# Mamba, causal attention and mixture-of-experts layer with a final layer norm

A Trainium2 kernel in Tile, and a series of changes to it. Each change is traced through the code, then its result is given.

The kernel carries four batches of 256 tokens through a Mamba block, causal attention, top-4 routing over 16 experts with a shared expert, and a final layer norm. Python generators yield pieces of work, and `weave` and literal step strings fix how these pieces interleave; inside `tc.manual_schedule` that order holds on the compute engines. Matmul results go to eight PSUM banks that pools with one to three slots share, and `bank` rotates through a list of free ones. Blocks 0 to 7 run before `tc.If`, blocks 40 to 46 inside it, and blocks 8 to 39 after it. Semaphores are derived from the reads and writes of each tile, and a tile takes its slot at its first write and keeps it until its last reader.

## The inputs

The reference program's inputs, by name, type and shape:

~~~text
L0_attn_x: float32 [4, 256, 256]
L0_attn_W_in: float32 [1024, 256]
L0_attn_conv_w: float32 [512, 4]
L0_attn_conv_b: float32 [512]
L0_attn_W_x: float32 [160, 512]
L0_attn_W_dt: float32 [512, 128]
L0_attn_b_dt: float32 [512]
L0_attn_A_log: float32 [512, 16]
L0_attn_Dp: float32 [512]
L0_attn_W_out: float32 [256, 512]
L0_ffn_positions: int32 [2, 128]
L0_ffn_ln1_w: float32 [256]
L0_ffn_ln2_w: float32 [256]
L0_ffn_q_w: float32 [3072, 256]
L0_ffn_kv_w: float32 [4160, 256]
L0_ffn_o_w: float32 [256, 2048]
L0_ffn_gate_w: float32 [16, 256]
L0_ffn_w1: float32 [16, 352, 256]
L0_ffn_w2: float32 [16, 256, 176]
L0_ffn_sh_gu_w: float32 [704, 256]
L0_ffn_sh_down_w: float32 [256, 352]
~~~

## The kernel

This version passes the check below. Parts that the changes do not touch are left out, as marked.

~~~python
from contextlib import ExitStack
from itertools import chain
import concourse.bass as bass
import concourse.tile as tile
from concourse import mybir
from concourse.bass import ds, ts
from concourse.masks import make_causal_mask, make_identity
from concourse._compat import with_exitstack
F32 = mybir.dt.float32
I32 = mybir.dt.int32
AF = mybir.ActivationFunctionType
ALU = mybir.AluOpType
AX = mybir.AxisListType
PSUM = bass.MemoryType.PSUM
DRAM = bass.MemoryType.DRAM
P = 128
B, S, D = 4, 256, 256
T = B * S
NT = T // P
HT = T // 512
KD = D // P
DI = 512
NC = DI // P
NS = 16
DC = 4
BY_PE = (1,)
NH = 16
HG = 4
HD = 128
QHD = 192
NE, FI, TOPK = 16, 176, 4
SHI = 352
NRC = NE * FI // P
NSC = (SHI + P - 1) // P
NCH = NRC + NSC
LN_EPS, RMS_EPS = 1e-5, 1e-6
CAP = T
NB = (T * TOPK) // P + NE - 1
NB_ALL = (T * TOPK) // P + NE // 2
NB_EARLY = 8
assert NB_EARLY * P <= (B - 1) * S * TOPK - NE * (P - 1) + P - 1
PLANNED = [range(0, NB_EARLY), range(NB_EARLY, 2 * NB_EARLY), range(2 * NB_EARLY, NB_ALL), range(NB_ALL, NB)]
ROW = D + 2 * NE
FAR = 8191
NEG = -1e30
# ... lines 46 to 64 left out
):
    nc = tc.nc
    TB = S // P
    NP = NC // 2
    scale = QHD**-0.5
    const = ctx.enter_context(tc.tile_pool(name="const", bufs=1))
    state = ctx.enter_context(tc.tile_pool(name="state", bufs=1))
    small = ctx.enter_context(tc.tile_pool(name="small", bufs=3))
    dram = ctx.enter_context(tc.tile_pool(name="dram", bufs=1, space=DRAM))
    x1 = [state.tile([P, TB, D], F32, name=f"x1_{b}") for b in range(B)]
    rows = dram.tile([NE * CAP + P, ROW], F32, name="rows")
    results = [dram.tile([T, D], F32, name=f"results{i}") for i in range(2)]
    bc_dram = [dram.tile([2, NS, S], F32, name=f"bc_dram{b}") for b in range(B)]
    chan_sb = const.tile([P, NC, DC + 3 + NS], F32, name="chan_sb")
# ... lines 79 to 82 left out
    a_neg = const.tile([P, NC, NS], F32, name="a_neg")
    norms_sb = const.tile([P, 2, KD], F32, name="norms_sb")
    gate_sb = const.tile([P, KD, NE], F32, name="gate_sb")
    ident = const.tile([P, P], F32, name="ident")
    mask = const.tile([P, 3 * P], F32, name="mask")
    upper = const.tile([P, P], F32, name="upper")
    ones = const.tile([P, P], F32, name="ones")
    zeros = const.tile([P, ROW], F32, name="zeros")
    ranks = const.tile([P, TB, TOPK], F32, name="ranks")
    starts = const.tile([P, NE], F32, name="starts")
    dest = const.tile([P, NT], F32, name="dest")
    total = const.tile([P, NE], F32, name="total")
    minus_half = const.tile([P, NT], F32, name="minus_half")
    eps = const.tile([P, 1], F32, name="eps")
    sh_up = const.tile([P, NSC, 2, KD, P], F32, name="sh_up")
    sh_down = const.tile([P, NSC, D], F32, name="sh_down")
    w_o_sb = const.tile([P, NH, D], F32, name="w_o_sb")
    qk_in = ctx.enter_context(tc.tile_pool(name="qk_in", bufs=3))
    v_in = ctx.enter_context(tc.tile_pool(name="v_in", bufs=2))
    a_x = ctx.enter_context(tc.tile_pool(name="a_x", bufs=2))
    a_x2 = ctx.enter_context(tc.tile_pool(name="a_x2", bufs=2))
    a_qk = ctx.enter_context(tc.tile_pool(name="a_qk", bufs=3))
    a_v = ctx.enter_context(tc.tile_pool(name="a_v", bufs=2))
    a_p = ctx.enter_context(tc.tile_pool(name="a_p", bufs=3))
    a_xn = ctx.enter_context(tc.tile_pool(name="a_xn", bufs=2))
    r_tmp = ctx.enter_context(tc.tile_pool(name="r_tmp", bufs=1))
    a_at = ctx.enter_context(tc.tile_pool(name="a_at", bufs=10))
    r_xs = ctx.enter_context(tc.tile_pool(name="r_xs", bufs=2))
    e_w = ctx.enter_context(tc.tile_pool(name="e_w", bufs=NSC + 1))
    e_tmp = ctx.enter_context(tc.tile_pool(name="e_tmp", bufs=2))
    pq_ps = ctx.enter_context(tc.tile_pool(name="pq_ps", bufs=1, space=PSUM))
    px_ps = ctx.enter_context(tc.tile_pool(name="px_ps", bufs=1, space=PSUM))
    sc_ps = ctx.enter_context(tc.tile_pool(name="sc_ps", bufs=1, space=PSUM))
    pt_ps = ctx.enter_context(tc.tile_pool(name="pt_ps", bufs=1, space=PSUM))
    acc_ps = ctx.enter_context(tc.tile_pool(name="acc_ps", bufs=1, space=PSUM))
    gu_ps = None
    psum = ExitStack()
    da_ps = psum.enter_context(tc.tile_pool(name="da_ps", bufs=1, space=PSUM))
    h_ps = psum.enter_context(tc.tile_pool(name="h_ps", bufs=1, space=PSUM))
    mamba = ExitStack()
    m_w = mamba.enter_context(tc.tile_pool(name="m_w", bufs=1))
    m_x = mamba.enter_context(tc.tile_pool(name="m_x", bufs=2))
    m_keep = mamba.enter_context(tc.tile_pool(name="m_keep", bufs=1))
    m_two = mamba.enter_context(tc.tile_pool(name="m_two", bufs=2))
    m_tmp = mamba.enter_context(tc.tile_pool(name="m_tmp", bufs=4))
    m_bc = mamba.enter_context(tc.tile_pool(name="m_bc", bufs=2))
    m_s = mamba.enter_context(tc.tile_pool(name="m_s", bufs=3))
    m_hc = mamba.enter_context(tc.tile_pool(name="m_hc", bufs=2))
    w_in_sb = m_w.tile([P, 2 * NC, KD, P], F32, name="w_in_sb")
    w_x_sb = m_w.tile([P, NC, P + 2 * NS], F32, name="w_x_sb")
    w_dt_sb = m_w.tile([P, NC, P], F32, name="w_dt_sb")
    w_out_sb = m_w.tile([P, NC, D], F32, name="w_out_sb")
    taps = m_w.tile([P, NC, DC, P], F32, name="taps")
    xts = {}
    def load_x(b):
        xt = m_x.tile([P, KD, S], F32, tag="xt", name=f"xt{b}")
        nc.sync.dma_start(xt, x_t[:, :, ds(b * S, S)])
        xts[b] = xt
# ... lines 141 to 154 left out
    das = [da_ps.tile([P, 2, S], F32, name=f"da{i}") for i in range(2)]
# ... lines 156 to 180 left out
    def bank(shape, name):
        banks.append(banks.pop(0))
        return banks[-1][0].tile(shape, F32, tag=banks[-1][1], name=name)
    def transposed(srcs, which, dst, name):
        yield PE, 2 * P
        pt = bank([P, KD, S], f"tr{name}")
        for i, xn in enumerate(srcs):
            for k in range(KD):
                nc.tensor.transpose(pt[:, k, ts(i, P)], xn[:, ts(k, P)], ident)
        yield DVE, 2 * (S + OP)
        for k in range(KD):
            nc.vector.tensor_scalar_mul(dst[:, k, :], pt[:, k, :], norms_sb[:, which, k : k + 1])
    xnTs, p_os, x2s, x_nats, xns_of, xss, slots, soft = {}, {}, {}, {}, {}, {}, {}, {}
    OP, TINY = 60, 120
    PE, ACT, DVE, POOL, LATER = "PE", "ACT", "DVE", "POOL", "LATER"
    LOGS = "LOGS"
    xcs, zss, deltas, us, ys, bcs = {}, {}, {}, {}, {}, {}
    def pair(pool, tag, b):
        return [pool.tile([P, 2, S], F32, tag=f"{tag}{p}", name=f"{tag}{b}_{p}") for p in range(NP)]
    def project(b, m, pt=None):
# ... lines 201 to 207 left out
        return pt
    def tap(acc, pt, p, j):
        for k in range(DC - 1):
            o = DC - 1 - k
# ... lines 212 to 214 left out
    def last_tap(b, p, pt):
        acc = m_tmp.tile([P, 2, S], F32, tag="t", name=f"acc{b}_{p}")
# ... lines 217 to 220 left out
    def first_front():
# ... lines 222 to 226 left out
        dt, bc = sc_ps.tile([P, 2 * S], F32, tag="sc", name="dt"), pt_ps.tile([2 * NS, S], F32, tag="pt", name="bc")
        def warm(n):
            for _ in range(n):
                nc.tensor.matmul(dt[:, S:], zeros[:, 0:P], zeros[:, 0:S], start=True, stop=True)
        warm(8)
        pts = [project(0, 2 * p) for p in range(NP)]
        pzs = [project(0, NC), project(0, NC + 2, h_ps.tile([P, 2, S], F32, tag="h", name="z0_1"))]
# ... lines 234 to 248 left out
        dt_sb = m_keep.tile([P, S], F32, tag="dt_sb", name="dt_sb0")
        nc.scalar.copy(dt_sb, dt[:, 0:S])
        bc_sb = m_keep.tile([2 * NS, S], F32, tag="bc_sb", name="bc_sb0")
# ... lines 252 to 256 left out
        es, ws = ([m_tmp.tile([P, 2, S], F32, tag="t", name=f"{x}0_{p}") for p in range(NP)] for x in "ew")
# ... lines 258 to 261 left out
        for p in range(NP):
            for j in range(2):
                nc.scalar.activation(es[p][:, j, :], pts[p][:, j, :], AF.Abs, bias=b_dt(2 * p + j))
            nc.scalar.activation(es[p], es[p], AF.Exp, scale=-1.0)
            for j in range(2):
                nc.vector.tensor_scalar(
                    delta[p][:, j, :], pts[p][:, j, :], b_dt(2 * p + j), 0.0, ALU.add, ALU.max
                )
            nc.vector.tensor_scalar(ws[p], es[p], 1.0, -1.0, ALU.add, ALU.add)
            (nc.gpsimd if p else nc.vector).tensor_tensor(ws[p], es[p], ws[p], ALU.subtract)
            if p == 0:
                nc.vector.tensor_tensor(delta[p], delta[p], ws[p], ALU.add)
        for p in range(NP):
            nc.scalar.activation(pts[p], es[p], AF.Ln, bias=1.0)
        for p in range(NP):
            if p:
                nc.vector.tensor_tensor(delta[p], delta[p], ws[p], ALU.add)
            nc.vector.tensor_tensor(delta[p], delta[p], pts[p], ALU.add)
            nc.vector.tensor_tensor(u[p], delta[p], xc[p], ALU.mult)
            units[0][p].decay()
            units[0][p].feed()
        y_ps = [
            pool.tile([P, 2 * S], F32, tag=tag, name=f"y_ps{p}")
            for p, (pool, tag) in enumerate(((sc_ps, "sc"), (pt_ps, "pt")))
        ]
        for p in range(NP):
# ... lines 288 to 292 left out
    def turned_taps():
        for c in range(NC):
            for k in range(DC):
                nc.gpsimd.tensor_scalar(taps[:, c, k, :], ident, conv_w(c, k), None, ALU.mult)
    def conv_by_pe(b):
        xc = xcs[b] = pair(m_two, "xc", b)
        for p in range(NP):
# ... lines 300 to 302 left out
            xp = m_tmp.tile([P, 2, S], F32, tag="t", name=f"xp{b}_{p}")
# ... lines 304 to 314 left out
            acc = m_tmp.tile([P, 2, S], F32, tag="t", name=f"acc{b}_{p}")
# ... lines 316 to 320 left out
    def conv_steps(b):
        if b in BY_PE:
            return conv_by_pe(b)
        return conv_by_dve(b)
# ... lines 325 to 338 left out
    def delta_steps(b):
# ... lines 340 to 350 left out
        bc_sb = m_keep.tile([2 * NS, S], F32, tag="bc_sb", name=f"bc_sb{b}")
        nc.vector.tensor_copy(bc_sb, pt[0 : 2 * NS, 1, :])
        nc.sync.dma_start(bc_dram[b].rearrange("q n t -> (q n) t"), bc_sb)
        dt_sb = m_keep.tile([P, S], F32, tag="dt_sb", name=f"dt_sb{b}")
        nc.scalar.copy(dt_sb, pt[:, 0, :])
        delta = deltas[b] = pair(m_two, "de", b)
        es = [m_tmp.tile([P, 2, S], F32, tag="t", name=f"e{b}_{p}") for p in range(NP)]
# ... lines 358 to 369 left out
    def soft_steps(b):
# ... lines 371 to 378 left out
        for p in range(NP):
            yield DVE, 2 * S + OP
            w = m_tmp.tile([P, 2, S], F32, tag="t", name=f"w{b}_{p}")
            nc.vector.tensor_scalar(w, es[p], 1.0, -1.0, ALU.add, ALU.add)
            yield ACT, 2 * S
            nc.gpsimd.tensor_tensor(w, es[p], w, ALU.subtract)
            ws.append(w)
            for j in range(2):
                nc.scalar.mul(y[p][:, j, :], xc[p][:, j, :], d_skip(2 * p + j))
        yield LOGS, 10 * S
        for p in range(NP):
            nc.scalar.activation(es[p], es[p], AF.Ln, bias=1.0)
        for p in range(NP):
            yield POOL, 0
            nc.gpsimd.tensor_tensor(es[p], es[p], ws[p], ALU.add)
        for p in range(NP):
            yield DVE, 2 * S + OP
            nc.vector.tensor_tensor(delta[p], delta[p], es[p], ALU.add)
            yield POOL, 0
            nc.gpsimd.tensor_tensor(u[p], delta[p], xc[p], ALU.mult)
# ... lines 399 to 408 left out
    def next_x(b):
        x_nats[b] = m_keep.tile([P, TB, D], F32, tag="xn", name=f"x_nat{b}")
# ... lines 411 to 414 left out
    class Unit:
        NB = 2
# ... lines 417 to 420 left out
        def load(self):
            b, n = self.b, self.n
            if n % self.NB == 0 and self.p == 0:
                bc = bcs[b, n // self.NB] = m_bc.tile([P, 2, self.NB, S], F32, tag="bc", name=f"bc{b}_{n}")
                for q in range(2):
                    nc.sync.dma_start(bc[:, q], bc_dram[b][q, n : n + self.NB, :].partition_broadcast(P))
        def of_bc(self, q):
            bc = bcs[self.b, self.n // self.NB]
            return bc[:, q, self.n % self.NB, :].unsqueeze(1).to_broadcast([P, 2, S])
        def decay(self):
            for j in range(2):
                nc.scalar.activation(
                    das[self.p][:, j, 1:],
                    deltas[self.b][self.p][:, j, 1:],
                    AF.Exp,
                    scale=a_neg[:, 2 * self.p + j, self.n : self.n + 1],
                )
        def feed(self):
            self.dbx = m_s.tile([P, 2, S], F32, tag="dbx", name=f"dbx{self.id}")
            nc.gpsimd.tensor_tensor(self.dbx, us[self.b][self.p], self.of_bc(0), ALU.mult)
        def scan(self):
            if self.on_pool:
                self.h = m_hc.tile([P, 2, S], F32, tag="hc", name=f"hc{self.id}")
            else:
                self.h = h_ps.tile([P, 2, S], F32, tag="h", name=f"h{self.id}")
            flat = lambda t: t.rearrange("p b s -> p (b s)")
            nc.vector.tensor_tensor_scan(flat(self.h), flat(das[self.p]), flat(self.dbx), 0.0, ALU.mult, ALU.add)
        def weigh(self):
            if self.on_pool:
                self.hc = self.h
            else:
                self.hc = m_hc.tile([P, 2, S], F32, tag="hc", name=f"hc{self.id}")
            (nc.gpsimd if self.on_pool else nc.vector).tensor_tensor(self.hc, self.h, self.of_bc(1), ALU.mult)
        def add(self):
            if self.y_ps is None:
                y = ys[self.b][self.p]
                nc.gpsimd.tensor_tensor(y, y, self.hc, ALU.add)
            else:
                nc.tensor.matmul(
                    self.y_ps[self.p],
                    ident,
                    self.hc.rearrange("p b s -> p (b s)"),
                    start=False,
                    stop=(self.n == NS - 1),
                )
    def end_steps(b, y_ps=None):
        yield POOL, 0
        y, zs = ys.pop(b), zss.pop(b)
        for p in range(NP):
            if y_ps is None:
                nc.gpsimd.tensor_tensor(y[p], y[p], zs[p], ALU.mult)
            else:
                nc.vector.tensor_tensor(y[p], y_ps[p].rearrange("p (b s) -> p b s", b=2), zs[p], ALU.mult)
        for i in range(TB):
            yield PE, 4 * D
            if i == 0:
                pt = bank([P, TB, D], f"p_out{b}")
            for c in range(NC):
                nc.tensor.matmul(
                    pt[:, i, :], y[c // 2][:, c % 2, ts(i, P)], w_out_sb[:, c, :], start=(c == 0), stop=(c == NC - 1)
                )
        yield DVE, 2 * D + OP
        nc.vector.tensor_tensor(pt, pt, x_nats.pop(b), ALU.add)
        yield DVE, 2 * D + 4 * TINY
        mv = small.tile([P, TB, 2], F32, tag="mv", name=f"mv{b}")
        for i in range(TB):
            st = small.tile([P, 6], F32, tag="st", name=f"st{b}_{i}")
            nc.vector.bn_stats(st, pt[:, i, :])
            nc.vector.bn_aggr(mv[:, i, :], st)
        yield POOL, 0
        rstd = small.tile([P, 2 * TB], F32, tag="rstd", name=f"rstd{b}")
        nc.gpsimd.tensor_scalar(rstd[:, 0:TB], mv[:, :, 1], 1.0 + RMS_EPS, RMS_EPS * LN_EPS, ALU.mult, ALU.add)
        nc.gpsimd.tensor_scalar(rstd[:, TB:], mv[:, :, 1], LN_EPS, None, ALU.add)
        nc.gpsimd.tensor_tensor(rstd, rstd, minus_half[:, 0 : 2 * TB], ALU.pow)
        yield DVE, 2 * (D + OP)
        xns = xns_of[b] = [a_xn.tile([P, D], F32, tag="xn", name=f"xn{b}_{i}") for i in range(TB)]
        for i in range(TB):
            nc.vector.tensor_scalar(xns[i], pt[:, i, :], mv[:, i, 0:1], rstd[:, i : i + 1], ALU.subtract, ALU.mult)
        yield DVE, 2 * (D + OP)
        for i in range(TB):
            nc.vector.tensor_scalar(
                x1[b][:, i, :], pt[:, i, :], mv[:, i, 0:1], rstd[:, TB + i : TB + i + 1], ALU.subtract, ALU.mult
            )
    def first_end(y_ps):
        y, zs, x_nat = ys.pop(0), zss.pop(0), x_nats.pop(0)
        pt = acc_ps.tile([P, TB, D], F32, tag="acc", name="p_out0")
        def weigh(p):
            nc.vector.tensor_tensor(y[p], y_ps[p].rearrange("p (b s) -> p b s", b=2), zs[p], ALU.mult)
        def half(p):
            for i in range(TB):
                for j in range(2):
                    c = 2 * p + j
                    nc.tensor.matmul(
                        pt[:, i, :], y[p][:, j, ts(i, P)], w_out_sb[:, c, :], start=False, stop=(i == TB - 1 and c == NC - 1)
                    )
        nc.tensor.matmul(
            pt.rearrange("p i d -> p (i d)"), ident, x_nat.rearrange("p i d -> p (i d)"), start=True, stop=False
        )
        yield
        weigh(0)
        yield
        half(0)
        weigh(1)
        half(1)
        yield
        mv = small.tile([P, TB, 2], F32, tag="mv", name="mv0")
        for i in range(TB):
            st = small.tile([P, 6], F32, tag="st", name=f"st0_{i}")
            nc.vector.bn_stats(st, pt[:, i, :])
            nc.vector.bn_aggr(mv[:, i, :], st)
        rstd = small.tile([P, 2 * TB], F32, tag="rstd", name="rstd0")
        nc.gpsimd.tensor_scalar(rstd[:, 0:TB], mv[:, :, 1], 1.0 + RMS_EPS, RMS_EPS * LN_EPS, ALU.mult, ALU.add)
        nc.gpsimd.tensor_scalar(rstd[:, TB:], mv[:, :, 1], LN_EPS, None, ALU.add)
        nc.gpsimd.tensor_tensor(rstd, rstd, minus_half[:, 0 : 2 * TB], ALU.pow)
        yield
        xns = [a_xn.tile([P, D], F32, tag="xn", name=f"xn0_{i}") for i in range(TB)]
        for i in range(TB):
            nc.vector.tensor_scalar(xns[i], pt[:, i, :], mv[:, i, 0:1], rstd[:, i : i + 1], ALU.subtract, ALU.mult)
        xnTs[0] = a_x.tile([P, KD, S], F32, tag="xnT", name="xnT0")
        turned = transposed(xns, 0, xnTs[0], "a0")
        next(turned)
        next(turned)
        for i in range(TB):
            nc.vector.tensor_scalar(
                x1[0][:, i, :], pt[:, i, :], mv[:, i, 0:1], rstd[:, TB + i : TB + i + 1], ALU.subtract, ALU.mult
            )
        drain(turned)
        yield
    def turn_steps(b):
        xnTs[b] = a_x.tile([P, KD, S], F32, tag="xnT", name=f"xnT{b}")
        yield from transposed(xns_of.pop(b), 0, xnTs[b], f"a{b}")
    parts = (slice(0, P), slice(P, 3 * P))
    wqks, wvs, vs = {}, {}, {}
    def load_v(b, g):
        wvs[b, g] = v_in.tile([P, KD * HG * HD], F32, tag="wv", name=f"wv{b}_{g}")
        nc.sync.dma_start(wvs[b, g], w_qkv[g][:, 2, :])
    class Values:
        def __init__(self, b, g, i):
            self.b, self.g, self.i = b, g, i
            if i == 0:
                vs[b, g] = a_v.tile([P, TB, HG * HD], F32, tag="v", name=f"v{b}_{g}")
            self.pt = pq_ps.tile([P, HG * HD], F32, tag="pq", name=f"pv{b}_{g}_{i}")
# ... lines 563 to 575 left out
    class Head:
        def __init__(self, b, hd):
            self.b, self.hd, self.id = b, hd, f"{b}_{hd}"
        def load(self):
            g, hh = divmod(self.hd, HG)
            self.w = qk_in.tile([P, 2, KD, HD], F32, tag="wqk", name=f"wqk{self.id}")
            nc.sync.dma_start(self.w.rearrange("p j k d -> p j (k d)"), w_qkv[g][:, 0:2, ts(hh, KD * HD)])
        def qk(self):
            self.pq = pq_ps.tile([P, 2, S], F32, tag="pq", name=f"pqk{self.id}")
# ... lines 585 to 589 left out
        def keep_qk(self):
            self.qk_sb = a_qk.tile([P, 2, S], F32, tag="qk", name=f"qk{self.id}")
            nc.scalar.copy(self.qk_sb, self.pq)
# ... lines 593 to 596 left out
        def least(self):
            self.pr = a_p.tile([P, 3 * P], F32, tag="pr", name=f"pr{self.id}")
            self.mx = small.tile([P, 2], F32, tag="mx", name=f"mx{self.id}")
# ... lines 600 to 610 left out
        def exps(self):
            self.sm = small.tile([P, 2], F32, tag="sm", name=f"sm{self.id}")
# ... lines 613 to 621 left out
        def parts_of_one(self):
            nc.vector.reciprocal(self.sm, self.sm)
        def norm(self):
            for j, cols in enumerate(parts):
                nc.scalar.mul(self.pr[:, cols], self.pr[:, cols], self.sm[:, j : j + 1])
        def turn(self):
            self.pt = pt_ps.tile([P, 3 * P], F32, tag="pt", name=f"pt{self.id}")
            for j in range(3):
                nc.tensor.transpose(self.pt[:, ts(j, P)], self.pr[:, ts(j, P)], ident)
        def keep_turned(self, engine):
            self.pT = a_p.tile([P, 3 * P], F32, tag="pT", name=f"pT{self.id}")
            (nc.scalar.copy if engine == "ACT" else nc.vector.tensor_copy)(self.pT, self.pt)
        def values(self):
            v, hh = vs[self.b, self.hd // HG], self.hd % HG
            self.av = pt_ps.tile([P, S], F32, tag="pt", name=f"av{self.id}")
            nc.tensor.matmul(self.av, v[:, 0, ts(hh, HD)], self.pT[:, 0:S], start=True, stop=False)
            nc.tensor.matmul(self.av[:, P:], v[:, 1, ts(hh, HD)], self.pT[:, S:], start=False, stop=True)
        def keep_values(self):
            self.at = a_at.tile([P, S], F32, tag="at", name=f"at{self.id}")
            nc.scalar.copy(self.at, self.av)
    heads = [Head(b, hd) for b in range(B) for hd in range(NH)]
    def out_steps(b, slot):
        for hd in range(NH):
# ... lines 645 to 647 left out
            if hd == 0:
                pt = p_os[b] = acc_ps.tile([P, TB, D], F32, tag="acc", name=f"p_o{b}")
# ... lines 650 to 659 left out
    def norm_steps(b):
        yield ACT, 2 * S
        pt = p_os.pop(b)
        ss = small.tile([P, TB], F32, tag="ss", name=f"ss{b}")
        xs = xss[b] = r_xs.tile([P, TB, ROW], F32, tag="xs", name=f"xs{b}")
# ... lines 665 to 667 left out
        rs = small.tile([P, TB], F32, tag="rs", name=f"rs2_{b}")
# ... lines 669 to 682 left out
    def keep(slot):
        while kept and kept[0][0] <= slot:
            b = kept.pop(0)[1]
            nc.sync.dma_start(results[0].rearrange("(p q) d -> p q d", p=P)[:, ts(b, TB), :], x1[b])
    def route_steps(b):
# ... lines 688 to 690 left out
        x2 = x2s[b] = a_x2.tile([P, KD, S], F32, tag="x2T", name=f"x2T{b}")
# ... lines 692 to 700 left out
        mx = small.tile([P, TB, 1], F32, tag="r_mx", name=f"r_mx{b}")
        nc.vector.tensor_reduce(mx, lg, AX.X, ALU.max)
        pe = small.tile([P, TB, NE + 8 - TOPK], F32, tag="r_pe", name=f"r_pe{b}")
# ... lines 704 to 708 left out
        top = small.tile([P, TB, 8], F32, tag="r_top", name=f"r_top{b}")
        rest = small.tile([P, TB, NE + 8 - TOPK], F32, tag="r_rest", name=f"r_rest{b}")
# ... lines 711 to 715 left out
        sel = small.tile([P, TB, NE], F32, tag="r_sel", name=f"r_sel{b}")
# ... lines 717 to 725 left out
        cs = small.tile([P, TB, NE], F32, tag="r_cs", name=f"r_cs{b}")
# ... lines 727 to 740 left out
        rsm = small.tile([P, TB, 1], F32, tag="r_sm", name=f"r_sm{b}")
# ... lines 742 to 747 left out
        oh = r_tmp.tile(full, F32, tag="r_oh", name=f"r_oh{b}")
# ... lines 749 to 753 left out
        slot = small.tile([P, TB, TOPK], I32, tag="r_slot", name=f"r_slot{b}")
# ... lines 755 to 780 left out
    def shared_steps(b):
        acts = []
        def chunk(c):
            yield PE, 4 * S
            x2 = x2s[b]
            if b == B - 1 and c == NSC - 1:
                gu = sc_bank.rearrange("p (j s) -> p j s", j=2)
            else:
                gu = bank([P, 2, S], f"gus{b}_{c}")
            for j in range(2):
                for k in range(KD):
                    nc.tensor.matmul(
                        gu[:, j, :], sh_up[:, c, j, k, :], x2[:, k, :], start=(k == 0), stop=(k == KD - 1)
                    )
            yield ACT, S
            th = e_tmp.tile([P, S], F32, tag="th", name=f"ths{b}_{c}")
            nc.scalar.activation(th, gu[:, 0, :], AF.Tanh, scale=0.5)
            yield DVE, 2 * (S + OP)
            nc.vector.scalar_tensor_tensor(th, th, 1.0, gu[:, 0, :], ALU.add, ALU.mult)
            if b in LATE:
                if c == 0:
                    late_sb = v_in.tile([P, KD * HG * HD], F32, tag="wv", name=f"late{b}")
                    late[b] = [late_sb[:, ts(i, S)] for i in range(NSC)]
                act = late[b][c]
            else:
                act = e_w.tile([P, S], F32, tag="act", name=f"acts{b}_{c}")
            nc.vector.scalar_tensor_tensor(act, th, 0.5, gu[:, 1, :], ALU.mult, ALU.mult)
            acts.append(act)
        def total():
            for i in range(TB):
                yield PE, 3 * D
                if i == 0:
                    acc = bank([P, TB, D], f"acc_s{b}")
                for c in range(NSC):
                    nc.tensor.matmul(
                        acc[:, i, :], acts[c][:, ts(i, P)], sh_down[:, c, :], start=(c == 0), stop=(c == NSC - 1)
                    )
            yield DVE, 2 * D + OP
            nc.vector.tensor_tensor(x1[b], x1[b], acc, ALU.add)
            kept.append((now + 2, b))
        return [*(chunk(c) for c in range(NSC)), *([] if b in LATE else [total()])]
# ... lines 822 to 843 left out
    def plan_steps(early):
# ... lines 845 to 848 left out
        nb8 = b_c.tile([P, NE, T // P], F32, tag="nb8", name=f"nb8_{early}")
# ... lines 850 to 855 left out
        nb = small.tile([P, NE], F32, tag="p_nb", name=f"nb{early}")
        nc.vector.tensor_reduce(nb, nb8, AX.X, ALU.add)
        cum = small.tile([P, 1 + NE], F32, tag="p_cum", name=f"cum{early}")
# ... lines 859 to 861 left out
        else:
            left = small.tile([P, NE], F32, tag="p_left", name="left")
# ... lines 864 to 867 left out
        for g in PLANNED[0:1] if early else PLANNED[1:]:
# ... lines 869 to 876 left out
            x = small.tile([P, n_of], F32, tag=f"p_x{s}", name=f"p_x{s}")
            nc.vector.tensor_reduce(x, seen[:, :, 1:], AX.X, ALU.add)
            nc.vector.tensor_scalar(expert_at[s], x, float(NE - 1), None, ALU.min)
            if early:
                at = b_c.tile(full, F32, name="p_at")
            else:
                at = a_v.tile([P, TB, HG * HD], F32, tag="v", name=f"p_at{s}").rearrange("p i d -> p (i d)")
# ... lines 884 to 915 left out
    def load_block(s):
        row = registers("r", s, mybir.EngineType.SP)
        if s < NB_ALL:
            xb = b_x.tile([P, ROW], F32, tag="xb", name=f"xb{s}")
        else:
            xb = r_xs.tile([P, TB, ROW], F32, tag="xs", name=f"xb{s}")[:, 0, :]
        nc.sync.dma_start(xb, rows[ds(row, P), :])
        xbs[s] = xb
    def places(s):
        t = small.tile([P, 2, NE], F32, tag="b_t", name=f"b_t{s}")
# ... lines 926 to 931 left out
        pool, tag = (b_d, "b") if s < NB_ALL else (small, "x")
        dw = pool.tile([P, 2], F32, tag=f"{tag}_dw", name=f"b_dw{s}")
        nc.vector.tensor_reduce(dw, t, AX.X, ALU.add)
        to = pool.tile([P, 1], I32, tag=f"{tag}_to", name=f"b_to{s}")
        nc.vector.tensor_scalar(to, dw[:, 0:1], -1.0, float(FAR), ALU.mult, ALU.add)
        dws[s] = (dw, to)
    def gate_up(s):
        xb = xbs[s]
        pt = pt_ps.tile([P, KD, P], F32, tag="pt", name=f"xbt{s}")
        for k in range(KD):
            nc.tensor.transpose(pt[:, k, :], xb[:, ts(k, P)], ident)
        xT = b_t.tile([P, KD, P], F32, tag="t", name=f"xT{s}")
        nc.vector.tensor_tensor(xT, pt, norms_sb[:, 1, :].unsqueeze(2).to_broadcast([P, KD, P]), ALU.mult)
        yield
        x = registers("x", s, mybir.EngineType.PE)
        x_of[s] = x
        gu = gu_ps.tile([P, 2, FI], F32, tag="gu", name=f"gu{s}")
        for k in range(KD):
            nc.tensor.matmul(
                gu,
                xT[:, k, :],
                w1[:, ds(x, 1), k::KD, :].rearrange("p x j f -> p (x j) f"),
                start=(k == 0),
                stop=(k == KD - 1),
            )
        th = e_tmp.tile([P, FI], F32, tag="th", name=f"thb{s}")
        nc.scalar.activation(th, gu[:, 0, :], AF.Tanh, scale=0.5)
        nc.vector.scalar_tensor_tensor(th, th, 1.0, gu[:, 0, :], ALU.add, ALU.mult)
        act = acts[s % len(acts)]
        nc.vector.scalar_tensor_tensor(act[:, 0:FI], th, 0.5, gu[:, 1, :], ALU.mult, ALU.mult)
        yield
    def down(s):
# ... lines 964 to 970 left out
        aT = b_t.tile([P, 2, P], F32, tag="t", name=f"aT{s}")
# ... lines 972 to 975 left out
        yb = pool.tile([P, D], F32, tag=tag, name=f"yb{s}")
# ... lines 977 to 981 left out
        ys = a_at.tile([P, S], F32, tag="at", name=f"ys{s}")
# ... lines 983 to 994 left out
    def last_norms():
        held = w1.rearrange("p e j f -> p (e j f)")[:, 0 : 3 * NT * D].rearrange("p (k q d) -> p k q d", k=3, q=NT)
        def load_sum(k, n):
            for q in range(0, NT, n):
                nc.sync.dma_start(
                    held[:, k, ds(q, n), :], results[k].rearrange("(p q) d -> p q d", p=P)[:, ds(q, n), :]
                )
        load_sum(0, NT // 2)
        load_sum(1, TB)
        mv = const.tile([P, NT, 2], F32, name="mv2")
        rstd = const.tile([P, NT], F32, name="rstd2")
        shift = const.tile([P, NT], F32, name="shift")
        nc.scalar.activation(rstd[:, 0:1], eps, AF.Sqrt)
        accs, whole = {}, {}
        for j, b in enumerate(LATE):
            for i in range(TB):
                pool, tag = (gu_ps, "gu") if j * TB + i < 3 else (pt_ps, "pt")
                acc = accs[b * TB + i] = pool.tile([P, D], F32, tag=tag, name=f"acc{b}_{i}")
                for c in range(NSC):
                    nc.tensor.matmul(acc, late[b][c][:, ts(i, P)], sh_down[:, c, :], start=(c == 0), stop=False)
        def put(q, engine, queue):
            o = held[:, 2, q, :]
            src, r = accs[q], rstd[:, q : q + 1]
            if engine == ACT:
                nc.scalar.activation(o, src, AF.Identity, bias=shift[:, q : q + 1], scale=r)
            else:
                nc.vector.tensor_scalar(o, src, mv[:, q, 0:1], r, ALU.subtract, ALU.mult)
            queue.dma_start(out[ts(q, P), :], o)
        def roots(b):
            q = ts(b, TB)
            nc.vector.reciprocal(rstd[:, q], rstd[:, q])
        def shifts(b):
            q = ts(b, TB)
            nc.vector.scalar_tensor_tensor(shift[:, q], mv[:, q, 0], -1.0, rstd[:, q], ALU.mult, ALU.mult)
        for b in range(B):
            if b not in LATE:
                pool, tag = ((px_ps, "px"), (pq_ps, "pq"))[b]
                acc = pool.tile([P, TB, D], F32, tag=tag, name=f"acc{b}")
                whole[b] = acc.rearrange("p i d -> p (i d)")
                for i in range(TB):
                    accs[b * TB + i] = acc[:, i, :]
        idle = acc_ps.tile([P, TB, D], F32, tag="acc", name="idle")
        for _ in range(4):
            nc.tensor.matmul(idle[:, 0, :], zeros[:, 0:P], zeros[:, 0:D], start=True, stop=True)
        def add_sum(k, b):
            if b in LATE:
                for i in range(TB):
                    nc.tensor.matmul(accs[b * TB + i], ident, held[:, k, b * TB + i, :], start=False, stop=(k == 1))
            else:
                nc.tensor.matmul(
                    whole[b],
                    ident,
                    held[:, k, ts(b, TB), :].rearrange("p i d -> p (i d)"),
                    start=(k == 0),
                    stop=(k == 1),
                )
        for b in range(B):
            add_sum(0, b)
        for b in range(B):
            q = ts(b, TB)
            add_sum(1, b)
            for i in range(TB):
                st = small.tile([P, 6], F32, tag="st", name=f"st2_{b}_{i}")
                nc.vector.bn_stats(st, accs[b * TB + i])
                nc.vector.bn_aggr(mv[:, b * TB + i, :], st)
                if b and i == 0:
                    roots(b - 1)
                    shifts(b - 1)
            nc.scalar.activation(rstd[:, q], mv[:, q, 1], AF.Sqrt, bias=eps)
            if b:
                for i in range(TB):
# ... lines 1066 to 1069 left out
        put(NT - 2, ACT, nc.scalar)
    def blocks(first, end):
        n = NB_EARLY if first < NB_EARLY else 2
        for s in range(first, min(first + n, end)):
            load_block(s)
        yield
        if first < NB_EARLY:
            for s in range(first, end):
                places(s)
            yield
        ups, downs = {}, {}
        for s in range(first, end + 3):
            if s + n < end:
                load_block(s + n)
            if s < end:
                ups[s] = gate_up(s)
                next(ups[s])
                if s >= NB_EARLY:
                    places(s)
                yield
            if first + 1 <= s <= end:
                next(ups.pop(s - 1))
                yield
            if s >= first + 3:
                next(downs.pop(s - 3))
                yield
            if first + 2 <= s <= end + 1:
                downs[s - 2] = down(s - 2)
                next(downs[s - 2])
                yield
    xbs, x_of, dws = {}, {}, {}
    first_blocks = blocks(0, NB_EARLY)
    def in_bank(steps, free):
        while True:
            kept, banks[:] = banks[:], free
            piece = next(steps, None)
            free[:], banks[:] = banks, kept
            if piece is None:
                return
            yield piece
    N_U = NS * NP
    AHEAD = 8
    units = [[Unit(b, n, p) for n in range(NS) for p in range(NP)] for b in range(B)]
    def drain(*gens):
        for g in gens:
            for _ in g:
                pass
# ... lines 1117 to 1120 left out
    class Job:
        def __init__(self, slot, steps, urgent=False, slots=1, behind=None):
            self.slot, self.steps, self.urgent, self.slots, self.behind = slot, steps, urgent, slots, behind
            self.next, self.since, self.lag = None, 0, 0
# ... lines 1125 to 1128 left out
    budget = {PE: 0, ACT: 0, DVE: 0}
    def weave(*engines, lag=1, free=False, other=0):
        for name, row in work.items():
            while row:
                job = at_work.get(name) or next((j for j in row if j.may_begin(row)), None)
                if job is None:
                    break
                at_work[name] = job
                if job.next is None or job.next[0] == LATER:
                    job.next = next(job.steps, ())
                if job.next:
                    engine, cost = job.next
                    job.since += 1
                    if engine not in engines or engine in (ACT, DVE, POOL) and job.since <= job.lag:
                        break
                    if not free and not job.urgent and budget.get(engine, 0) < 0:
                        break
                    if engine in budget:
                        budget[engine] -= cost
                    job.next = next(job.steps, ())
                    job.lag, job.since = (lag if engine == PE else other if job.next and job.next[0] != engine else 0), 0
                if job.next:
                    if engine == DVE and job.next[0] == DVE:
                        continue
                    break
                row.remove(job)
                del at_work[name]
    def drain_all():
        for row in work.values():
            drain(*(job.steps for job in row))
            row.clear()
        at_work.clear()
# ... lines 1161 to 1165 left out
    N_RAMP = N_U + 2
# ... lines 1167 to 1183 left out
    with tc.manual_schedule(engines=compute):
        turned_taps()
        y_ps = first_front()
        for u in units[0]:
            u.y_ps = y_ps
        stream[4].load()
        work["px"] += [Job(0, conv_steps(1)), Job(0, delta_steps(1))]
        work["soft"].append(Job(0, soft_steps(1)))
        for i, u in enumerate(stream[:N_RAMP]):
            if i == N_U - 2:
                drain_all()
                end = first_end(y_ps)
                next(end)
            if i == N_U:
                banks[:] = [(px_ps, "px"), (pq_ps, "pq")]
                sc_bank = sc_ps.tile([P, 512], F32, tag="sc", name="sc_bank")
            if i % 4 == 0 and i:
                stream[i + 4].load()
            if i == 1:
                late_tiles = [zeros[:, 0:1], w_o_sb[:, 0, 0:1], sh_down[:, 0, 0:1]]
                late_tiles += [sh_up[:, c, 0, 0, 0:1] for c in range(NSC)]
                for t in late_tiles:
                    nc.scalar.copy(t, zeros[:, 1:2])
            if i == 6:
                nc.sync.dma_start(
                    results[1].rearrange("(p i) d -> p i d", p=P), zeros[:, 0:D].unsqueeze(1).to_broadcast([P, NT, D])
                )
                nc.sync.dma_start(w_o_sb, w_o)
                for c in range(NSC):
                    nc.sync.dma_start(sh_up[:, c], w_up[NRC + c])
                nc.sync.dma_start(sh_down, w_down[:, NRC:, :])
            n = stream[i + 2]
            u.scan()
            n.feed()
            weave(PE, ACT, POOL, lag=1, free=True, other=2)
            if i == N_U - 1:
                next(end)
            u.weigh()
            n.decay()
            if i >= N_U:
                next(end)
            u.add()
            if i == N_U - 1:
                next(end)
            weave(PE, ACT, DVE, LOGS, lag=1, free=True, other=2)
        drain(end)
        del stream[:N_RAMP]
        load = iter(())
        values = None
        budget.update({PE: 0, ACT: 0, DVE: 0})
        banks[:] = [(px_ps, "px")]
        for now in range(B * NH + 3):
            b, hd = divmod(now, NH)
            if hd == 0 and b < B:
                begin(b)
            if now == (B - 1) * NH:
                mamba.close()
                psum.close()
                gu_ps = ctx.enter_context(tc.tile_pool(name="gu_ps", bufs=3, space=PSUM))
                b_c = ctx.enter_context(tc.tile_pool(name="b_c", bufs=1))
                b_x = ctx.enter_context(tc.tile_pool(name="b_x", bufs=NB_EARLY))
                b_t = ctx.enter_context(tc.tile_pool(name="b_t", bufs=4))
                b_d = ctx.enter_context(tc.tile_pool(name="b_d", bufs=NB_EARLY))
                w1 = b_c.tile([P, NE, 2 * KD, FI], F32, name="w1")
                w2 = b_c.tile([P, NE, 2, D], F32, name="w2")
                acts = [b_c.tile([P, 2 * P], F32, name=f"actb{i}") for i in range(2)]
                past = {g.start: b_c.tile([P, len(g), 1 + NE], F32, name=f"past{g.start}") for g in PLANNED}
                edges = b_c.tile([P, 2, T // P], F32, name="edges")
                numbers = b_c.tile([P, NB], F32, name="numbers")
                used = b_c.tile([P, NE + 1], F32, name="used")
                first = b_c.tile([P, 1], F32, name="first")
                expert_at, row_at = (
                    {g.start: b_c.tile([P, len(g)], I32, name=f"{x}_at{g.start}") for g in PLANNED} for x in ("expert", "row")
                )
                n_blocks = b_c.tile([P, 1], I32, name="n_blocks")
# ... lines 1259 to 1332 left out
            if h2:
                h2.values()
            weave(PE, ACT, POOL)
            if h1:
                h1.parts_of_one()
            weave(ACT, DVE, POOL)
            if h2:
                h2.keep_values()
            if n1:
                n1.decay()
            weave(LOGS)
# ... lines 1344 to 1359 left out
        scattered = scatter_steps(b, 0)
        free = [(acc_ps, "acc")]
        main_blocks = blocks(NB_EARLY, NB_ALL)
        shared = in_bank(chain(*shared_steps(b - 1), *shared_steps(b)), free)
        steps = {"b": first_blocks, "m": main_blocks, "c": chained, "p": planned, "r": scattered, "s": shared}
        for x in "ccccbbbbccbbbcbccbbbcbbcbcbbbcbccbbcbrpbpssppbbbsbbbbussbbbbppbbbsbbbbbbssbssssssbms":
            if x == "u":
                free.append((px_ps, "px"))
            elif x == "r":
                drain(steps[x])
            else:
                next(steps[x], None)
        drain(*(steps[x] for x in "bcpr"))
        banks[:] = [(px_ps, "px"), (pq_ps, "pq")]
    n = nc.values_load(
# ... lines 1375 to 1378 left out
    )
    with tc.If(n > NB_ALL):
        drain(blocks(NB_ALL, NB))
    with tc.manual_schedule(engines=compute):
        for x in "sssmss":
            next(steps[x], None)
        drain(shared, main_blocks)
        last_norms()
def _layouts(i):
    import numpy as np
    f32 = np.float32
    def up(rows):
        return rows.reshape(-1, P, KD, P).transpose(0, 3, 2, 1)
    def padded(rows):
        return np.concatenate([rows, np.zeros((NSC * P - SHI, rows.shape[1]), f32)])
# ... lines 1394 to 1428 left out
def kernel(**inputs):
# ... lines 1430 to 1437 left out
    for name, a in _layouts(given).items():
        a = _np.ascontiguousarray(a)
        arrays[f"in_{name}_dram"] = a
        args.append(nc.dram_tensor(f"in_{name}_dram", a.shape, _mybir.dt.from_np(a.dtype), kind="ExternalInput").ap())
    args.append(nc.dram_tensor("out_0_dram", (T, D), _mybir.dt.float32, kind="ExternalOutput").ap())
# ... lines 1443 to 1447 left out
~~~

## The check

Each version is built for the chip and then run in the instruction-level simulator with its race detector on. The run must end, and the outputs must be finite and agree with the reference within bounds. A version can fail by a data race (a PSUM bank conflict among them), a semaphore race, a deadlock, NaN or inf, wrong values, a read of memory that it has not written, or a refusal by the build. The simulator fills memory that was never written with NaN and refuses most reads of bytes that still belong to an earlier tile. Tile gives a tile its slot at its first write; tiles of one tag take their slots in the order in which the code first writes them, while other ready work may be reordered; a deadlock over slots is found when the kernel is built.

## Change 1, to the kernel above

~~~diff
--- before.py
+++ after.py
@@ -1005,7 +1005,7 @@
         rstd = const.tile([P, NT], F32, name="rstd2")
         shift = const.tile([P, NT], F32, name="shift")
         nc.scalar.activation(rstd[:, 0:1], eps, AF.Sqrt)
-        accs, whole = {}, {}
+        accs = {}
         for j, b in enumerate(LATE):
             for i in range(TB):
                 pool, tag = (gu_ps, "gu") if j * TB + i < 3 else (pt_ps, "pt")
@@ -1027,32 +1027,24 @@
             q = ts(b, TB)
             nc.vector.scalar_tensor_tensor(shift[:, q], mv[:, q, 0], -1.0, rstd[:, q], ALU.mult, ALU.mult)
         for b in range(B):
-            if b not in LATE:
+            q = ts(b, TB)
+            if b in LATE:
+                for k in range(2):
+                    for i in range(TB):
+                        nc.tensor.matmul(accs[b * TB + i], ident, held[:, k, b * TB + i, :], start=False, stop=(k == 1))
+            else:
                 pool, tag = ((px_ps, "px"), (pq_ps, "pq"))[b]
                 acc = pool.tile([P, TB, D], F32, tag=tag, name=f"acc{b}")
-                whole[b] = acc.rearrange("p i d -> p (i d)")
+                for k in range(2):
+                    nc.tensor.matmul(
+                        acc.rearrange("p i d -> p (i d)"),
+                        ident,
+                        held[:, k, q, :].rearrange("p i d -> p (i d)"),
+                        start=(k == 0),
+                        stop=(k == 1),
+                    )
                 for i in range(TB):
                     accs[b * TB + i] = acc[:, i, :]
-        idle = acc_ps.tile([P, TB, D], F32, tag="acc", name="idle")
-        for _ in range(4):
-            nc.tensor.matmul(idle[:, 0, :], zeros[:, 0:P], zeros[:, 0:D], start=True, stop=True)
-        def add_sum(k, b):
-            if b in LATE:
-                for i in range(TB):
-                    nc.tensor.matmul(accs[b * TB + i], ident, held[:, k, b * TB + i, :], start=False, stop=(k == 1))
-            else:
-                nc.tensor.matmul(
-                    whole[b],
-                    ident,
-                    held[:, k, ts(b, TB), :].rearrange("p i d -> p (i d)"),
-                    start=(k == 0),
-                    stop=(k == 1),
-                )
-        for b in range(B):
-            add_sum(0, b)
-        for b in range(B):
-            q = ts(b, TB)
-            add_sum(1, b)
             for i in range(TB):
                 st = small.tile([P, 6], F32, tag="st", name=f"st2_{b}_{i}")
                 nc.vector.bn_stats(st, accs[b * TB + i])
~~~

The change merges the two add_sum passes of last_norms into one loop that adds both held sums for a batch right before its statistics, and drops the idle matmuls and the whole dictionary. Two things are to be checked: whether every accs region is opened by one start=True matmul and receives both sums before bn_stats, and whether no remaining line uses whole, idle or add_sum.

With TB = 2, `accs` holds eight regions. The four of the `LATE` batches are opened by `start=(c == 0)`, take three `sh_down` products with `stop=False`, and now receive `held[:, 0]` and `held[:, 1]` with `start=False`. For each other batch one matmul covers all TB * D = 512 columns of its px or pq tile with `start=(k == 0)`, and the k = 1 matmul adds to it.

Three gu slots, pt, px and pq are six separate 2 KiB banks. The Trainium skill's page "PSUM — Partial Sum Buffer" states that a first matmul clears written-bits only in its own bank, so no opening harms another sum. Both k matmuls stand ahead of `nc.vector.bn_stats(st, accs[b * TB + i])`, which waits for the writers of its operand.

`whole` and `add_sum` are printed only in removed lines, and the `idle` product of zeros has no printed reader. `put` reads `accs`, whose entries for batch b are all assigned before the statistics of trip b. Each region therefore still holds both sums when it is read.

Verdict: it passes the check.

Result: the version passed the check.

## Change 2, to the kernel above

~~~diff
--- before.py
+++ after.py
@@ -1362,7 +1362,7 @@
         main_blocks = blocks(NB_EARLY, NB_ALL)
         shared = in_bank(chain(*shared_steps(b - 1), *shared_steps(b)), free)
         steps = {"b": first_blocks, "m": main_blocks, "c": chained, "p": planned, "r": scattered, "s": shared}
-        for x in "ccccbbbbccbbbcbccbbbcbbcbcbbbcbccbbcbrpbpssppbbbsbbbbussbbbbppbbbsbbbbbbssbssssssbms":
+        for x in "ccccbbbbccbbbcbccbbbcbbcbcbbbcbccbbcbrpbpssppbbbsbbbbussbbbbppbbbsbbbbbbssbssssssbm":
             if x == "u":
                 free.append((px_ps, "px"))
             elif x == "r":
~~~

The change removes the last "s" from the step string before tc.If, so one piece of shared runs after the conditional instead of before it. Two things are to be checked: whether the gu and th tiles of the chunk split by tc.If leave free every slot its blocks need, and whether every shared piece still runs, with late filled, before last_norms reads it.

`shared` yields three times per chunk, and batches 2 and 3 have NSC = 3 chunks each. Call 14 runs the matmuls of chunk 1 of batch 3, call 15 its Tanh into `ths3_1`, call 16 the two `scalar_tensor_tensor` reads. The string now holds 14 "s". From "u" on, `free` alternates: chunks 2_1, 2_2, 3_0 and 3_1 take acc, px, acc, px. So `gus3_1` holds the single px slot at `tc.If`, and all its readers are traced behind it.

`banks[:] = [(px_ps, "px"), (pq_ps, "pq")]` is set right before the conditional, whose blocks draw from it, px first, in lines of `down` that are left out; the conditional is scheduled as one unit. Freeing px needs call 16, which needs `ths3_1`. Tag "th" is also first written by `thb40` to `thb46` inside the conditional, earlier in the code, so `ths3_1` must follow them. The conditional waits for px, px for `ths3_1`, and `ths3_1` for the conditional.

For `late`, "sssmss" brings the calls to 19, all of them, before `last_norms`. That place is in order, but the build stops at the circle.

Verdict: it deadlocks.

Result: the version deadlocked.

~~~text
DeadlockException: Deadlock detected!
Tile actt40_5588 (needed by I-5500, BassTileConditionalBlock from kernel.py::1380) is waiting for a slot of tag 'px' of pool 'px_ps' (bufs=1); all of that tag's slots are held by gus3_1_5466.
If the tiles on a line above must be live at the same time, raise bufs= for their tag or give some of them another tag.
  line 1443, in kernel: with _tile.TileContext(nc) as tc:
~~~

## Change 3, on top of change 1

~~~diff
--- before.py
+++ after.py
@@ -193,7 +193,6 @@
     xnTs, p_os, x2s, x_nats, xns_of, xss, slots, soft = {}, {}, {}, {}, {}, {}, {}, {}
     OP, TINY = 60, 120
     PE, ACT, DVE, POOL, LATER = "PE", "ACT", "DVE", "POOL", "LATER"
-    LOGS = "LOGS"
     xcs, zss, deltas, us, ys, bcs = {}, {}, {}, {}, {}, {}
     def pair(pool, tag, b):
         return [pool.tile([P, 2, S], F32, tag=f"{tag}{p}", name=f"{tag}{b}_{p}") for p in range(NP)]
@@ -385,7 +384,7 @@
             ws.append(w)
             for j in range(2):
                 nc.scalar.mul(y[p][:, j, :], xc[p][:, j, :], d_skip(2 * p + j))
-        yield LOGS, 10 * S
+        yield ACT, 10 * S
         for p in range(NP):
             nc.scalar.activation(es[p], es[p], AF.Ln, bias=1.0)
         for p in range(NP):
@@ -501,51 +500,6 @@
             nc.vector.tensor_scalar(
                 x1[b][:, i, :], pt[:, i, :], mv[:, i, 0:1], rstd[:, TB + i : TB + i + 1], ALU.subtract, ALU.mult
             )
-    def first_end(y_ps):
-        y, zs, x_nat = ys.pop(0), zss.pop(0), x_nats.pop(0)
-        pt = acc_ps.tile([P, TB, D], F32, tag="acc", name="p_out0")
-        def weigh(p):
-            nc.vector.tensor_tensor(y[p], y_ps[p].rearrange("p (b s) -> p b s", b=2), zs[p], ALU.mult)
-        def half(p):
-            for i in range(TB):
-                for j in range(2):
-                    c = 2 * p + j
-                    nc.tensor.matmul(
-                        pt[:, i, :], y[p][:, j, ts(i, P)], w_out_sb[:, c, :], start=False, stop=(i == TB - 1 and c == NC - 1)
-                    )
-        nc.tensor.matmul(
-            pt.rearrange("p i d -> p (i d)"), ident, x_nat.rearrange("p i d -> p (i d)"), start=True, stop=False
-        )
-        yield
-        weigh(0)
-        yield
-        half(0)
-        weigh(1)
-        half(1)
-        yield
-        mv = small.tile([P, TB, 2], F32, tag="mv", name="mv0")
-        for i in range(TB):
-            st = small.tile([P, 6], F32, tag="st", name=f"st0_{i}")
-            nc.vector.bn_stats(st, pt[:, i, :])
-            nc.vector.bn_aggr(mv[:, i, :], st)
-        rstd = small.tile([P, 2 * TB], F32, tag="rstd", name="rstd0")
-        nc.gpsimd.tensor_scalar(rstd[:, 0:TB], mv[:, :, 1], 1.0 + RMS_EPS, RMS_EPS * LN_EPS, ALU.mult, ALU.add)
-        nc.gpsimd.tensor_scalar(rstd[:, TB:], mv[:, :, 1], LN_EPS, None, ALU.add)
-        nc.gpsimd.tensor_tensor(rstd, rstd, minus_half[:, 0 : 2 * TB], ALU.pow)
-        yield
-        xns = [a_xn.tile([P, D], F32, tag="xn", name=f"xn0_{i}") for i in range(TB)]
-        for i in range(TB):
-            nc.vector.tensor_scalar(xns[i], pt[:, i, :], mv[:, i, 0:1], rstd[:, i : i + 1], ALU.subtract, ALU.mult)
-        xnTs[0] = a_x.tile([P, KD, S], F32, tag="xnT", name="xnT0")
-        turned = transposed(xns, 0, xnTs[0], "a0")
-        next(turned)
-        next(turned)
-        for i in range(TB):
-            nc.vector.tensor_scalar(
-                x1[0][:, i, :], pt[:, i, :], mv[:, i, 0:1], rstd[:, TB + i : TB + i + 1], ALU.subtract, ALU.mult
-            )
-        drain(turned)
-        yield
     def turn_steps(b):
         xnTs[b] = a_x.tile([P, KD, S], F32, tag="xnT", name=f"xnT{b}")
         yield from transposed(xns_of.pop(b), 0, xnTs[b], f"a{b}")
@@ -929,10 +883,9 @@
             past[group_of(s).start][:, s - group_of(s).start, 0:NE].unsqueeze(1).to_broadcast([P, 2, NE]),
             ALU.mult,
         )
-        pool, tag = (b_d, "b") if s < NB_ALL else (small, "x")
-        dw = pool.tile([P, 2], F32, tag=f"{tag}_dw", name=f"b_dw{s}")
+        dw = b_d.tile([P, 2], F32, tag="b_dw", name=f"b_dw{s}")
         nc.vector.tensor_reduce(dw, t, AX.X, ALU.add)
-        to = pool.tile([P, 1], I32, tag=f"{tag}_to", name=f"b_to{s}")
+        to = b_d.tile([P, 1], I32, tag="b_to", name=f"b_to{s}")
         nc.vector.tensor_scalar(to, dw[:, 0:1], -1.0, float(FAR), ALU.mult, ALU.add)
         dws[s] = (dw, to)
     def gate_up(s):
@@ -1184,18 +1137,16 @@
         for i, u in enumerate(stream[:N_RAMP]):
             if i == N_U - 2:
                 drain_all()
-                end = first_end(y_ps)
-                next(end)
             if i == N_U:
                 banks[:] = [(px_ps, "px"), (pq_ps, "pq")]
+                end = end_steps(0, y_ps)
+                next(end)
+                next(end)
                 sc_bank = sc_ps.tile([P, 512], F32, tag="sc", name="sc_bank")
+                for _ in range(TB):
+                    next(end)
             if i % 4 == 0 and i:
                 stream[i + 4].load()
-            if i == 1:
-                late_tiles = [zeros[:, 0:1], w_o_sb[:, 0, 0:1], sh_down[:, 0, 0:1]]
-                late_tiles += [sh_up[:, c, 0, 0, 0:1] for c in range(NSC)]
-                for t in late_tiles:
-                    nc.scalar.copy(t, zeros[:, 1:2])
             if i == 6:
                 nc.sync.dma_start(
                     results[1].rearrange("(p i) d -> p i d", p=P), zeros[:, 0:D].unsqueeze(1).to_broadcast([P, NT, D])
@@ -1208,17 +1159,16 @@
             u.scan()
             n.feed()
             weave(PE, ACT, POOL, lag=1, free=True, other=2)
-            if i == N_U - 1:
-                next(end)
             u.weigh()
             n.decay()
-            if i >= N_U:
-                next(end)
             u.add()
-            if i == N_U - 1:
-                next(end)
-            weave(PE, ACT, DVE, LOGS, lag=1, free=True, other=2)
-        drain(end)
+            weave(PE, ACT, DVE, lag=1, free=True, other=2)
+        turn = turn_steps(0)
+        while 0 not in xns_of:
+            next(end)
+        next(turn)
+        next(turn)
+        drain(end, turn)
         del stream[:N_RAMP]
         load = iter(())
         values = None
@@ -1332,7 +1282,6 @@
                 h2.keep_values()
             if n1:
                 n1.decay()
-            weave(LOGS)
             if u1:
                 u1.add()
             if h1:
@@ -1372,7 +1321,7 @@
     with tc.If(n > NB_ALL):
         drain(blocks(NB_ALL, NB))
     with tc.manual_schedule(engines=compute):
-        for x in "sssmss":
+        for x in "ssm":
             next(steps[x], None)
         drain(shared, main_blocks)
         last_norms()
~~~

The change replaces first_end with end_steps plus turn_steps, folds LOGS into ACT, puts every dw and to tile in b_d, drops the late_tiles copies and shortens the step string after tc.If. Two things are to be checked: whether y_ps is complete and read before sc_bank takes its slot, and whether b_d has free b_dw and b_to slots for the blocks inside tc.If.

N_U is 32, and batch 0's units add into `y_ps` in trips 0 to 31. In trip 32 the first `next(end)` stops at `yield POOL, 0`; the second traces both `tensor_tensor` reads of `y_ps`. `sc_bank` is named after that and takes tag "sc" at its first write, once `y_ps[0]` has been read. The later `next(end)` calls run the projection, `turn_steps` the transposes, and `drain(end, turn)` the write of `x1[0]`. `drain_all()` in trip 30 completes batch 1's relabelled Ln before `stream[32]` feeds. For batches 2 and 3 `weave(PE, ACT, POOL)` and `weave(ACT, DVE, POOL)` now offer the engine that this piece names, in place of `weave(LOGS)`.

`b_d` has NB_EARLY = 8 slots. Blocks 0 to 7 fill them and are done before `drain(*(steps[x] for x in "bcpr"))`. The one "m" before `tc.If` only loads blocks 8 and 9. Inside it 47 - 40 = 7 blocks write b_dw and b_to, so seven released slots cover them all.

The `late_tiles` copies touched zeros or tiles that the loads of trip 6 overwrite whole. After "ssm", `drain(shared, main_blocks)` runs the last shared pieces before `last_norms`.

Verdict: it passes the check.

Result: the version passed the check.

## Change 4, on top of change 3

~~~diff
--- before.py
+++ after.py
@@ -267,15 +267,12 @@
                     delta[p][:, j, :], pts[p][:, j, :], b_dt(2 * p + j), 0.0, ALU.add, ALU.max
                 )
             nc.vector.tensor_scalar(ws[p], es[p], 1.0, -1.0, ALU.add, ALU.add)
-            (nc.gpsimd if p else nc.vector).tensor_tensor(ws[p], es[p], ws[p], ALU.subtract)
-            if p == 0:
-                nc.vector.tensor_tensor(delta[p], delta[p], ws[p], ALU.add)
-        for p in range(NP):
-            nc.scalar.activation(pts[p], es[p], AF.Ln, bias=1.0)
-        for p in range(NP):
-            if p:
-                nc.vector.tensor_tensor(delta[p], delta[p], ws[p], ALU.add)
-            nc.vector.tensor_tensor(delta[p], delta[p], pts[p], ALU.add)
+            nc.vector.tensor_tensor(ws[p], es[p], ws[p], ALU.subtract)
+            nc.vector.tensor_tensor(delta[p], delta[p], ws[p], ALU.add)
+        for p in range(NP):
+            nc.scalar.activation(es[p], es[p], AF.Ln, bias=1.0)
+        for p in range(NP):
+            nc.vector.tensor_tensor(delta[p], delta[p], es[p], ALU.add)
             nc.vector.tensor_tensor(u[p], delta[p], xc[p], ALU.mult)
             units[0][p].decay()
             units[0][p].feed()
@@ -1303,7 +1300,7 @@
         main_blocks = blocks(NB_EARLY, NB_ALL)
         shared = in_bank(chain(*shared_steps(b - 1), *shared_steps(b)), free)
         steps = {"b": first_blocks, "m": main_blocks, "c": chained, "p": planned, "r": scattered, "s": shared}
-        for x in "ccccbbbbccbbbcbccbbbcbbcbcbbbcbccbbcbrpbpssppbbbsbbbbussbbbbppbbbsbbbbbbssbssssssbms":
+        for x in "ccccbbbbccbbbcbccbbbcbbcbcbbbcbccbbcbrpbpssppbbbsbbbbussbbbbppbbbsbbbbbbssbssssssb":
             if x == "u":
                 free.append((px_ps, "px"))
             elif x == "r":
@@ -1321,7 +1318,7 @@
     with tc.If(n > NB_ALL):
         drain(blocks(NB_ALL, NB))
     with tc.manual_schedule(engines=compute):
-        for x in "ssm":
+        for x in "ssssmss":
             next(steps[x], None)
         drain(shared, main_blocks)
         last_norms()
~~~

The change makes first_front write its Ln into es and run the ws subtraction on VectorE, drops one "m" and one "s" before tc.If, and makes the string after it "ssssmss". Two things are to be checked: whether ws[p] has taken its value from es[p] before Ln overwrites it, and whether the shared chunk left open across tc.If holds no slot that its blocks need.

In the first loop of `first_front`, VectorE computes `ws[p]` from `es[p]` and adds it to `delta[p]`. Ln overwrites `es[p]` in a later loop, and the dependency on that read makes ScalarE wait. `delta[p]` then adds the new `es[p]`, so this place keeps the same sum.

The string now ends in "ssbssssssb" and holds 14 "s". Three calls per chunk put the matmuls of `gus3_1` at call 14, its Tanh into `ths3_1` at call 15 and its VectorE reads at call 16. `free`, alternating acc and px from "u" on, gives `gus3_1` the only px slot. Calls 15 and 16 are traced after `tc.If`.

The conditional's blocks draw px first from `banks[:] = [(px_ps, "px"), (pq_ps, "pq")]`, and it is scheduled whole, so it waits for `gus3_1`. That tile is released after call 16, which reads `ths3_1`. Blocks 40 to 46 write `thb{s}` under the same tag "th" earlier in the code, so `ths3_1` waits for the conditional. One px slot, one holder, and the circle is closed; the dropped "m" only loaded blocks 8 and 9.

Verdict: it deadlocks.

Result: the version deadlocked.

~~~text
DeadlockException: Deadlock detected!
Tile actt40_5561 (needed by I-5473, BassTileConditionalBlock from kernel.py::1318) is waiting for a slot of tag 'px' of pool 'px_ps' (bufs=1); all of that tag's slots are held by gus3_1_5460.
If the tiles on a line above must be live at the same time, raise bufs= for their tag or give some of them another tag.
  line 1381, in kernel: with _tile.TileContext(nc) as tc:
~~~

## Change 5, on top of change 3

~~~diff
--- before.py
+++ after.py
@@ -267,15 +267,12 @@
                     delta[p][:, j, :], pts[p][:, j, :], b_dt(2 * p + j), 0.0, ALU.add, ALU.max
                 )
             nc.vector.tensor_scalar(ws[p], es[p], 1.0, -1.0, ALU.add, ALU.add)
-            (nc.gpsimd if p else nc.vector).tensor_tensor(ws[p], es[p], ws[p], ALU.subtract)
-            if p == 0:
-                nc.vector.tensor_tensor(delta[p], delta[p], ws[p], ALU.add)
-        for p in range(NP):
-            nc.scalar.activation(pts[p], es[p], AF.Ln, bias=1.0)
-        for p in range(NP):
-            if p:
-                nc.vector.tensor_tensor(delta[p], delta[p], ws[p], ALU.add)
-            nc.vector.tensor_tensor(delta[p], delta[p], pts[p], ALU.add)
+            nc.vector.tensor_tensor(ws[p], es[p], ws[p], ALU.subtract)
+            nc.vector.tensor_tensor(delta[p], delta[p], ws[p], ALU.add)
+        for p in range(NP):
+            nc.scalar.activation(es[p], es[p], AF.Ln, bias=1.0)
+        for p in range(NP):
+            nc.vector.tensor_tensor(delta[p], delta[p], es[p], ALU.add)
             nc.vector.tensor_tensor(u[p], delta[p], xc[p], ALU.mult)
             units[0][p].decay()
             units[0][p].feed()
@@ -883,9 +880,10 @@
             past[group_of(s).start][:, s - group_of(s).start, 0:NE].unsqueeze(1).to_broadcast([P, 2, NE]),
             ALU.mult,
         )
-        dw = b_d.tile([P, 2], F32, tag="b_dw", name=f"b_dw{s}")
+        pool, tag = (b_d, "b") if s < NB_ALL else (small, "x")
+        dw = pool.tile([P, 2], F32, tag=f"{tag}_dw", name=f"b_dw{s}")
         nc.vector.tensor_reduce(dw, t, AX.X, ALU.add)
-        to = b_d.tile([P, 1], I32, tag="b_to", name=f"b_to{s}")
+        to = pool.tile([P, 1], I32, tag=f"{tag}_to", name=f"b_to{s}")
         nc.vector.tensor_scalar(to, dw[:, 0:1], -1.0, float(FAR), ALU.mult, ALU.add)
         dws[s] = (dw, to)
     def gate_up(s):
~~~

The change makes first_front write its Ln into es and run the ws subtraction on VectorE, and returns dw and to of blocks from NB_ALL on to the small pool. Two things are to be checked: whether ws[p] and delta[p] use each value of es[p] before and after Ln as intended, and whether three x_dw and x_to slots suffice for the blocks live inside tc.If.

For each p the first loop computes `ws[p]` as `es[p]` + 1 - 1, subtracts it from `es[p]` on VectorE and adds the result to `delta[p]`. The Ln loop comes after, so its in-place write waits for that read. The third loop adds the new `es[p]` to `delta[p]` before `u[p]`, `decay` and `feed` use it. Two `es` and two `ws` tiles fit the four slots of tag "t".

`small` has three slots, and only blocks 40 to 46 use x_dw and x_to. `places(s)` writes them in trip s; `down(s)` runs in trips s + 2 and s + 3. In trip 43 `places(43)` stands before the second half of `down(40)`, so the write of dw 43 waits for `down(40)`. `tc.If` lies outside `tc.manual_schedule`, and work that is ready may pass the waiting write. `down(40)` reads block 40's tiles; no tile of block 43's `places` feeds it, so the slot comes free; the kernel at the top has these same lines.

Blocks below NB_ALL stay in `b_d`: eight slots for blocks 0 to 7, then at most four open at once.

Verdict: it passes the check.

Result: the version passed the check.
